# Second-phase mixing reworked: results written in place into the kept activations, work split again between tensor, vector and scalar engines, PSUM banks reassigned, Sinkhorn halves reordered

A Trainium2 kernel in raw Bass, reviewed for correctness before it was run.

## The reference

~~~python
import numpy as np
import jax
import jax.numpy as jnp
def _softmax(x, axis=-1):
    return jax.nn.softmax(x, axis=axis)
def _gelu(x):
    return jax.nn.gelu(x, approximate=True)
def _silu(x):
    return jax.nn.silu(x)
def _sigmoid(x):
    return jax.nn.sigmoid(x)
def _layernorm(x, axis=-1, eps=1e-05):
    m = jnp.mean(x, axis=axis, keepdims=True)
    v = jnp.var(x, axis=axis, keepdims=True)
    return (x - m) / jnp.sqrt(v + eps)
def _scatter_add(tgt, idx, src, axis=0):
    return tgt.at[idx].add(src)
def _segment_sum(src, seg, n):
    return jax.ops.segment_sum(src, seg, n)
kernel_name = 'mk_flamingo_gated_d1_seqx_r4_394ff0'
def setup_inputs(seed: int=0):
    np.random.seed(seed)
    _w = jnp.asarray
    def _rec_inputs():
        import jax
        import jax.numpy as jnp
        _rk = jax.random.key(seed)
        x = -0.0003929 + 0.9999 * jax.random.normal(jax.random.fold_in(_rk, 1), (16, 128, 1024), jnp.float32)
        _lenS = 128 - jax.random.randint(jax.random.fold_in(_rk, 7), (16,), 0, max(1, 128 // 4) + 1, jnp.int32)
        _lenS2 = 128 - jax.random.randint(jax.random.fold_in(_rk, 8), (16,), 0, max(1, 128 // 4) + 1, jnp.int32)
        _ctx_4096P = jax.random.normal(jax.random.fold_in(_rk, 11), (16, 16, 1024), jnp.float32)
        _ctx_4096c = jax.random.dirichlet(jax.random.fold_in(_rk, 511), 0.3 * jnp.ones((16,), jnp.float32), (16, 128))
        _ctx_4096t = jnp.einsum('bsk,bkd->bsd', _ctx_4096c, _ctx_4096P)
        _ctx_4096t = _ctx_4096t * jax.lax.rsqrt(jnp.mean(jnp.square(_ctx_4096t)) + 1e-12) * 0.953939
        ctx_4096 = 2.81802e-05 + 1.00001 * (_ctx_4096t + 0.3 * jax.random.normal(jax.random.fold_in(_rk, 611), (16, 128, 1024), jnp.float32))
        _g = jax.random.normal(jax.random.fold_in(_rk, 9001), (2, 1), jnp.float32)
        _g = jnp.sign(_g) * jnp.maximum(jnp.abs(_g), 1.0) + (_g == 0) * 1.0
        g_xattn = _g[0]
        g_ffn = _g[1]
        return (x, ctx_4096, g_xattn, g_ffn)
    x, ctx_4096, g_xattn, g_ffn = _rec_inputs()
    def _L0_xattn_setup():
        import jax, jax.numpy as jnp
        import numpy as np
        EPS = 1e-08
        def _cosine_sim(a, b):
            na = jnp.maximum(jnp.sqrt(jnp.sum(a * a, axis=1)), EPS)
            nb = jnp.maximum(jnp.sqrt(jnp.sum(b * b, axis=1)), EPS)
            return jnp.sum(a * b, axis=1) / (na * nb)
        key = jax.random.key(seed)
        k1, k2, k3 = jax.random.split(key, 3)
        B, C, T, O, K = (8, 128, 1024, 128, 3)
        feature = jax.random.normal(k1, (B, C, T), dtype=jnp.float32)
        embedding = jax.random.normal(k2, (B, C, T), dtype=jnp.float32)
        weight = jax.random.normal(k3, (O, C, K), dtype=jnp.float32) * 0.05
        return {'feature': feature, 'embedding': embedding, 'weight': weight}
    _L0_xattn_all = _L0_xattn_setup()
    _L0_xattn_in = {k: v for k, v in _L0_xattn_all.items() if k in ('weight',)}
    del _L0_xattn_all
    def _L0_ffn_setup():
        import jax, jax.numpy as jnp
        import numpy as np
        N_STREAMS = 4
        DIM = 256
        SINKHORN_ITERS = 50
        SINKHORN_TAU = 0.1
        RMS_EPS = 1.1920929e-07
        def sinkhorn_log(logits, num_iters=SINKHORN_ITERS, tau=SINKHORN_TAU):
            Z = logits / tau
            u0 = jnp.zeros(Z.shape[:-1], Z.dtype)
            v0 = jnp.zeros_like(u0)
            def step(carry, _):
                u, v = carry
                u = -jax.nn.logsumexp(Z + v[..., None, :], axis=-1)
                v = -jax.nn.logsumexp(Z + u[..., :, None], axis=-2)
                return ((u, v), None)
            (u, v), _ = jax.lax.scan(step, (u0, v0), None, length=num_iters)
            return jnp.exp(Z + u[..., :, None] + v[..., None, :])
        key = jax.random.key(seed)
        ks = jax.random.split(key, 6)
        B, T = (4, 512)
        n, C = (N_STREAMS, DIM)
        wd = n * C
        x = jax.random.normal(ks[0], (B, T, wd), dtype=jnp.float32)
        W_res = 0.01 * jax.random.normal(ks[1], (n * n, wd), dtype=jnp.float32)
        W_pre = 0.01 * jax.random.normal(ks[2], (n, wd), dtype=jnp.float32)
        W_post = 0.01 * jax.random.normal(ks[3], (n, wd), dtype=jnp.float32)
        H_res_base = jnp.full((n, n), -0.5, dtype=jnp.float32)
        H_res_base = H_res_base.at[jnp.arange(n), jnp.arange(n)].set(0.0)
        H_pre_base = jnp.zeros((n,), dtype=jnp.float32).at[0].set(1.0)
        H_post_base = jnp.zeros((n,), dtype=jnp.float32)
        gate = jnp.array([5.0], dtype=jnp.float32)
        W_branch = 1.0 / np.sqrt(C) * jax.random.normal(ks[4], (C, C), dtype=jnp.float32)
        return {'x': x, 'W_res': W_res, 'W_pre': W_pre, 'W_post': W_post, 'H_res_base': H_res_base, 'H_pre_base': H_pre_base, 'H_post_base': H_post_base, 'gate': gate, 'W_branch': W_branch}
    _L0_ffn_all = _L0_ffn_setup()
    _L0_ffn_in = {k: v for k, v in _L0_ffn_all.items() if k in ('W_res', 'W_pre', 'W_post', 'H_res_base', 'H_pre_base', 'H_post_base', 'gate', 'W_branch')}
    del _L0_ffn_all
    return {'x': x, 'ctx_4096': ctx_4096, 'g_xattn': g_xattn, 'g_ffn': g_ffn, 'L0_xattn_weight': _L0_xattn_in['weight'], 'L0_ffn_W_res': _L0_ffn_in['W_res'], 'L0_ffn_W_pre': _L0_ffn_in['W_pre'], 'L0_ffn_W_post': _L0_ffn_in['W_post'], 'L0_ffn_H_res_base': _L0_ffn_in['H_res_base'], 'L0_ffn_H_pre_base': _L0_ffn_in['H_pre_base'], 'L0_ffn_H_post_base': _L0_ffn_in['H_post_base'], 'L0_ffn_gate': _L0_ffn_in['gate'], 'L0_ffn_W_branch': _L0_ffn_in['W_branch']}
def reference(x, ctx_4096, g_xattn, g_ffn, L0_xattn_weight, L0_ffn_W_res, L0_ffn_W_pre, L0_ffn_W_post, L0_ffn_H_res_base, L0_ffn_H_pre_base, L0_ffn_H_post_base, L0_ffn_gate, L0_ffn_W_branch):
    import jax
    import jax.numpy as jnp
    def _L0_xattn_ref(feature, embedding, weight):
        import jax, jax.numpy as jnp
        import numpy as np
        EPS = 1e-08
        def _cosine_sim(a, b):
            na = jnp.maximum(jnp.sqrt(jnp.sum(a * a, axis=1)), EPS)
            nb = jnp.maximum(jnp.sqrt(jnp.sum(b * b, axis=1)), EPS)
            return jnp.sum(a * b, axis=1) / (na * nb)
        B, C, T = feature.shape
        O = weight.shape[0]
        K = 3
        emb_l = jnp.pad(embedding[:, :, :-1], ((0, 0), (0, 0), (1, 0)))
        emb_r = jnp.pad(embedding[:, :, 1:], ((0, 0), (0, 0), (0, 1)))
        sim = jnp.stack([_cosine_sim(embedding, emb_l), _cosine_sim(embedding, embedding), _cosine_sim(embedding, emb_r)], axis=1)
        att = jnp.repeat(sim, C, axis=1)
        f_pad = jnp.pad(feature, ((0, 0), (0, 0), (1, 1)))
        inp_unf = jnp.stack([f_pad[:, :, k:k + T] for k in range(K)], axis=2)
        inp_unf = inp_unf.reshape(B, C * K, T)
        w_flat = weight.reshape(O, C * K)
        out = jnp.einsum('bit,oi->bot', inp_unf * att, w_flat)
        return out
    def _L0_ffn_ref(x, W_res, W_pre, W_post, H_res_base, H_pre_base, H_post_base, gate, W_branch):
        import jax, jax.numpy as jnp
        import numpy as np
        N_STREAMS = 4
        DIM = 256
        SINKHORN_ITERS = 50
        SINKHORN_TAU = 0.1
        RMS_EPS = 1.1920929e-07
        def sinkhorn_log(logits, num_iters=SINKHORN_ITERS, tau=SINKHORN_TAU):
            Z = logits / tau
            u0 = jnp.zeros(Z.shape[:-1], Z.dtype)
            v0 = jnp.zeros_like(u0)
            def step(carry, _):
                u, v = carry
                u = -jax.nn.logsumexp(Z + v[..., None, :], axis=-1)
                v = -jax.nn.logsumexp(Z + u[..., :, None], axis=-2)
                return ((u, v), None)
            (u, v), _ = jax.lax.scan(step, (u0, v0), None, length=num_iters)
            return jnp.exp(Z + u[..., :, None] + v[..., None, :])
        B, T, nC = x.shape
        n = N_STREAMS
        C = nC // n
        x_norm = x * jax.lax.rsqrt(jnp.mean(x * x, axis=-1, keepdims=True) + RMS_EPS)
        H_res_logits = (x_norm @ W_res.T).reshape(B, T, n, n) + H_res_base
        H_pre_logits = x_norm @ W_pre.T + H_pre_base
        H_post_logits = x_norm @ W_post.T + H_post_base
        H_res = sinkhorn_log(H_res_logits)
        H_pre = jax.nn.softmax(H_pre_logits, axis=-1)
        H_post = jax.nn.softmax(H_post_logits, axis=-1)
        g = jax.nn.sigmoid(gate)[0]
        I = jnp.eye(n, dtype=H_res.dtype)
        H_res = (1.0 - g) * I + g * H_res
        x_streams = x.reshape(B, T, n, C)
        x_pre = jnp.einsum('btnc,btn->btc', x_streams, H_pre)
        y = x_pre @ W_branch
        x_mixed = jnp.einsum('btij,btjc->btic', H_res, x_streams)
        y_distributed = jnp.einsum('btc,btn->btnc', y, H_post)
        return (x_mixed + y_distributed).reshape(B, T, nC)
    x = x + jnp.tanh(g_xattn[0]) * _L0_xattn_ref(_layernorm(x, axis=-1), ctx_4096, L0_xattn_weight)
    x = x + jnp.tanh(g_ffn[0]) * _L0_ffn_ref(_layernorm(x, axis=-1), L0_ffn_W_res, L0_ffn_W_pre, L0_ffn_W_post, L0_ffn_H_res_base, L0_ffn_H_pre_base, L0_ffn_H_post_base, L0_ffn_gate, L0_ffn_W_branch)
    return x
_drawn_inputs = setup_inputs
def setup_inputs(seed=0):
    import zlib
    import numpy as np
    out = dict(_drawn_inputs(seed))
    spreads = {'L0_ffn_H_post_base': (0.0, 0.533)}
    factors = {}
    for name, (base, spread) in spreads.items():
        noise = np.random.default_rng([zlib.crc32(name.encode()), seed]).standard_normal(out[name].shape)
        drawn = base * np.exp(spread * noise) if base else spread * noise
        out[name] = jnp.asarray(drawn.astype(out[name].dtype))
    for name, factor in factors.items():
        out[name] = (out[name] * factor).astype(out[name].dtype)
    return out
~~~

## The kernel before

This version passed the check below.

Parts that the change does not touch are left out, as marked.

~~~python
from contextlib import ExitStack
import concourse.bass as bass
from concourse import mybir
F32 = mybir.dt.float32
BF16 = mybir.dt.bfloat16
ALU = mybir.AluOpType
ACT = mybir.ActivationFunctionType
AX = mybir.AxisListType
P = 128
TAPS = 3
DOTS = 2
PARTS = 3
LN_EPS = 1e-5
RMS_EPS = 1.1920929e-07
COS_EPS = 1e-8
SINKHORN_ITERS = 50
SINKHORN_TAU = 0.1
def at(b, k=1, plus=0):
    reg, off = b
    return reg * (2 * k) + (off * k + plus)
def exists(b, n):
    return not isinstance(b[0], int) or 0 <= b[1] < n
def reused(b, depth):
    return not isinstance(b[0], int) or b[1] >= depth
def ahead(eng, value):
    return value if isinstance(value, int) else eng.snap(value)
def first(b):
    return isinstance(b[0], int) and b[1] == 0
def later(b, d):
    return (b[0], b[1] + d)
def group_of(tap, c):
    return (TAPS * c + tap) // P
def build(nc, x, ctx4, g_xattn, g_ffn, weight, w_res, w_pre, w_post, res_base, pre_base, post_base, gate,
          w_branch, out):
    NB, C, T = x.shape
    NS = pre_base.shape[0]
    DC = T // NS
    NL = NS * NS + 2 * NS
    LP = 32
    NCH = T // P
    H = T // 2
    MIX = (NS + 1) * NS // 2
    MIXD = NS * NS // 2
    HB = NB // 2
    halves = (slice(0, HB), slice(HB, NB))
    HALFWAY = SINKHORN_ITERS // 2
    QW = T // 4
    assert C == P and H == 512 and NB % 2 == 0 and DC == 2 * P
    with ExitStack() as stack:
        def sb(name, shape, dt=F32):
            return stack.enter_context(nc.sbuf_tensor(name, shape, dt))
        def ps(name, shape, dt=F32):
            return stack.enter_context(nc.psum_tensor(name, shape, dt))
        def sem(name):
            return stack.enter_context(nc.semaphore(name))
        ident = sb("ident", [P, P])
        ident_b = sb("ident_b", [P, P], BF16)
        ones = sb("ones", [P, P])
        unit = sb("unit", [P, DOTS, 32])
        pick = sb("pick", [NCH * 9, NCH, 3], BF16)
# ... lines 61 to 65 left out
        wl = sb("wl", [P, NCH, LP])
        wb = sb("wb", [P, 2, DC])
        row = sb("row", [1, LP])
        crow = sb("crow", [P, LP])
# ... lines 70 to 86 left out
        eps = sb("eps", [P, 1])
        sumx = sb("sumx", [P, 1])
        nmean = [sb(f"nmean{s}", [P, 1]) for s in range(2)]
        ssq = sb("ssq", [P, 1])
        sdx = sb("sdx", [P, 1])
        rsx = sb("rsx", [P, 1])
        ws = [sb(f"ws{s}", [P, TAPS, P]) for s in range(2)]
        gs = [sb(f"gs{k}", [P, T]) for k in range(TAPS)]
        x2 = [sb(f"x2{s}", [P, T]) for s in range(2)]
        bn2 = sb("bn2", [P, NB, 2, 6])
        xt = sb("xt", [P, NCH, P])
        lgs = sb("lgs", [P, P])
        keep = sb("keep", [P, NB, T])
        mv = sb("mv", [P, NB, 2])
        raw = sb("raw", [P, NB, LP])
        ve = sb("ve", [P, NB])
        rstd = sb("rstd", [P, NB])
        rms = sb("rms", [P, NB])
        rs = sb("rs", [P, NB])
        mx = sb("mx", [P, NB, 2])
        logit = sb("logit", [P, NB, NL])
        tmp = sb("tmp", [P, NB, NL])
        z = sb("z", [P, NB, NS, NS])
        zm = sb("zm", [P, NB, NS])
        kk = sb("kk", [P, NB, NS, NS])
        kt = sb("kt", [P, NB, NS, NS])
        ssum = sb("ssum", [P, NB, NS])
        av = sb("av", [P, NB, NS])
        bv = sb("bv", [P, NB, NS])
        ln_ = sb("ln_", [P, NB, NS])
        aij = sb("aij", [P, NB, NS * NS])
        hpp = sb("hpp", [P, NB, 2, NS])
        hsum = sb("hsum", [P, NB, 2])
        bias = sb("bias", [P, NB])
        pbias = sb("pbias", [P, NB])
        coefs = sb("coefs", [P, NB, 32])
        om = [sb(f"om{s}", [P, T]) for s in range(2)]
        dg = [sb(f"dg{s}", [P, MIX, P]) for s in range(2)]
        xp = sb("xp", [P, DC])
        xpt = sb("xpt", [P, 2, P])
        ys = [sb(f"ys{s}", [P, DC]) for s in range(2)]
        DM = ps("DM", [P, 2, 512])
        ATT = [ps(f"ATT{k}", [P, 512]) for k in range(TAPS)]
        CV = [ps(f"CV{h}", [P, 512]) for h in range(2)]
        XT = ps("XT", [P, 512])
        DT = DM[:, 0]
        RP = DM[0:NCH * 9, 1, 3 * P:3 * P + P // 2].bitcast(BF16)
        LGP = XT[:, 0:P]
        LG = XT[:, 0:LP]
        names = """wlz cdma ident unit pick sel wnat wl1 wlt wlc wgt cro crs tan tanv wgv fld padz con
            sq pr dots dsb dT nm nq inv ww sims hi res mid split RP rr att g sumx mvx ssq sdx rsx ws conv x2
            bn2 mv XT xt LGP lgs LG raw v1 a1 v2 ch
            mix pre1 pre xpT xpt y ysb seen mixd som sxp dg mixt mixo"""
        S = {n: sem("s_" + n) for n in names.split()}
        ein = [sem(f"s_ein{s}") for s in range(2)]
        xin = [sem(f"s_xin{s}") for s in range(2)]
        kept = [sem(f"s_kept{s}") for s in range(2)]
        prod = [sem(f"s_prod{e}") for e in range(2)]
        sink = [sem(f"s_sink{e}") for e in range(2)]
        outd = [sem(f"s_outd{s}") for s in range(2)]
        block = stack.enter_context(nc.Block())
        def steps(eng, step):
            for t in range(-2, 2):
                step((0, t))
            with eng.Fori(1, NB // 2 - 1) as i:
                step((i, 0))
                step((i, 1))
            for t in range(NB - 2, NB + 1):
                step((0, t))
        @block.sync
        def _(sp):
            def load_e(b):
                n = ahead(sp, at(b))
                if reused(b, 2):
                    sp.wait_ge(S["sq"], at(b, 1, -1))
                    sp.wait_ge(S["pr"], at(b, 1, -1))
                sp.dma_start(es[b[1] % 2][:], ctx4[bass.ds(n, 1)].rearrange("a c t -> (a c) t")
                             ).then_inc(ein[b[1] % 2], 16)
            def load_x(b):
                sp.dma_start(xs[b[1] % 2][:], x[bass.ds(at(b), 1)].rearrange("a c t -> (a c) t")
                             ).then_inc(xin[b[1] % 2], 16)
            def keep_x2(b):
                n = ahead(sp, at(b))
                sp.wait_ge(S["x2"], at(b, 2, 2))
                sp.dma_start(keep[:, bass.ds(n, 1), :].rearrange("p a t -> p (a t)"), x2[b[1] % 2][:]
                             ).then_inc(kept[b[1] % 2], 16)
            def step(u):
                if exists(later(u, 3), NB):
                    load_e(later(u, 3))
                keep_x2(u)
                if exists(later(u, 2), NB):
                    load_x(later(u, 2))
            load_e((0, 0))
            load_x((0, 0))
            sp.dma_start(w_nat[:], weight.rearrange("o c k -> o (c k)")).then_inc(S["wnat"], 16)
            sp.dma_start(row[:, 0:16], res_base.rearrange("(a i) j -> a (i j)", a=1)).then_inc(S["cdma"], 16)
            sp.dma_start(row[:, 16:20], pre_base.rearrange("(a i) -> a i", a=1)).then_inc(S["cdma"], 16)
            sp.dma_start(row[:, 20:24], post_base.rearrange("(a i) -> a i", a=1)).then_inc(S["cdma"], 16)
            sp.dma_start(row[:, 24:25], g_xattn.rearrange("(a i) -> a i", a=1)).then_inc(S["cdma"], 16)
            sp.dma_start(row[:, 25:26], g_ffn.rearrange("(a i) -> a i", a=1)).then_inc(S["cdma"], 16)
            sp.dma_start(row[:, 26:27], gate.rearrange("(a i) -> a i", a=1)).then_inc(S["cdma"], 16)
            load_e((0, 1))
            load_x((0, 1))
            sp.wait_ge(S["wlz"], 1)
            sp.dma_start(wl_nat[0:16, :], w_res).then_inc(S["wl1"], 16)
            sp.dma_start(wl_nat[16:20, :], w_pre).then_inc(S["wl1"], 16)
            sp.dma_start(wl_nat[20:24, :], w_post).then_inc(S["wl1"], 16)
            sp.dma_start(wb[:], w_branch.rearrange("(k c) n -> c k n", c=P)).then_inc(S["wl1"], 16)
            load_e((0, 2))
            for u in range(0, 2):
                step((0, u))
            with sp.Fori(1, NB // 2 - 2) as i:
                step((i, 0))
                step((i, 1))
            for u in range(NB - 4, NB):
                step((0, u))
            def store(b):
                n = ahead(sp, at(b))
                sp.wait_ge(S["mixd"], at(b, MIXD, MIXD))
                sp.sem_inc(S["seen"], 1)
                sp.wait_ge(S["mixo"], at(b, 2, 2))
                sp.sem_inc(S["seen"], 1)
                sp.dma_start(out[bass.ds(n, 1)].rearrange("a c t -> (a c) t"), om[b[1] % 2][:]
                             ).then_inc(outd[b[1] % 2], 16)
            with sp.Fori(0, NB // 2) as i:
                store((i, 0))
                store((i, 1))
            for s in range(2):
                sp.wait_ge(outd[s], 16 * NB // 2)
        def coef(b, c, n=1):
            return coefs[:, bass.ds(at(b), 1), c:c + n].rearrange("p a l -> p (a l)")
        def x2_of(b, j):
            return keep[:, bass.ds(at(b), 1), j * DC:(j + 1) * DC].rearrange("p a t -> p (a t)")
        @block.gpsimd
        def _(pool):
            pool.memset(wl_nat[:], 0.0).then_inc(S["wlz"], 1)
            pool.memset(ident[:], 0.0).then_inc(S["ident"], 1)
            pool.memset(ones[:], 1.0).then_inc(S["ident"], 1)
            pool.wait_ge(S["ident"], 2)
            pool.affine_select(out=ident[:], in_=ident[:], compare_op=ALU.not_equal, fill=1.0, base=0,
                               pattern=[[-1, P]], channel_multiplier=1).then_inc(S["ident"], 1)
            pool.memset(unit[:], 0.0).then_inc(S["unit"], 1)
            pool.wait_ge(S["unit"], 1)
            for m in range(DOTS):
                pool.memset(unit[:, m, m:m + 1], 1.0).then_inc(S["unit"], 1)
# ... lines 232 to 251 left out
            def products(b):
                s = b[1] % 2
                pool.wait_ge(ein[s], at((b[0], b[1] // 2 * 2), 8, 16))
                if reused(b, 2):
                    pool.wait_ge(S["dots"], at(b, 1, -1))
                pool.tensor_tensor(pr[s][:, 1:T], es[s][:, 1:T], es[s][:, 0:T - 1], ALU.mult
                                   ).then_inc(S["pr"], 1)
            one3 = ones[:, 0:3 * NCH].rearrange("p (q m) -> p q m", m=3)
            def split3(b):
                pool.wait_ge(S["sims"], at(b, 2, 2))
                if reused(b, 1):
                    pool.wait_ge(S["RP"], at(b))
                pool.tensor_tensor(split[:, :, :, 0], sims[:], one3, ALU.mult).then_inc(S["hi"], 1)
# ... lines 265 to 271 left out
            def step(t):
                if exists(later(t, 2), NB):
                    products(later(t, 2))
                if exists(later(t, 1), NB):
                    split3(later(t, 1))
            steps(pool, step)
            pool.wait_ge(S["a1"], 5)
            def multiply(i):
                shape = [P, HB, NS, NS]
                for n in range(2):
                    for e, hs in enumerate(halves):
                        v = (bv, av)[n][:, hs]
                        v = v.unsqueeze(2 + n).broadcast_to(shape)
                        if n or not isinstance(i, int) or i:
                            pool.wait_ge(sink[e], i * 4 + 2 * n)
                        pool.tensor_tensor(kt[:, hs], kk[:, hs], v, ALU.mult).then_inc(prod[e], 1)
            def run(start, end, unroll):
                with pool.Fori(start, end, unroll) as i:
                    for u in range(unroll):
                        multiply(i + u)
            multiply(0)
            run(1, HALFWAY, 4)
            pool.wait_ge(S["a1"], 8)
            run(HALFWAY, SINKHORN_ITERS, 5)
            pool.wait_ge(S["v1"], 6)
            def diagonals(b):
                if reused(b, 2):
                    pool.wait_ge(S["mixt"], at(b, 1, -1))
                pool.tensor_tensor(dg[b[1] % 2][:], ident[:].unsqueeze(1).broadcast_to([P, MIX, P]),
                                   coef(b, MIX, MIX).unsqueeze(2).broadcast_to([P, MIX, P]), ALU.mult
                                   ).then_inc(S["dg"], 1)
            diagonals((0, 0))
            diagonals((0, 1))
            with pool.Fori(1, NB // 2) as i:
                diagonals((i, 0))
                diagonals((i, 1))
        @block.scalar
        def _(act):
            act.wait_ge(S["unit"], 2 + DOTS)
            act.wait_ge(S["ident"], 3)
            act.activation(ident_b[:], ident[:], ACT.Copy).then_inc(S["con"], 1)
            act.wait_ge(S["crs"], 1)
            act.activation(gt[:, 0:2], crow[:, 24:26], ACT.Tanh).then_inc(S["tan"], 1)
            act.activation(gt[:, 4:5], crow[:, 26:27], ACT.Exp, scale=-1.0).then_inc(S["tan"], 1)
            def square(b):
                s = b[1] % 2
                act.wait_ge(ein[s], at((b[0], b[1] // 2 * 2), 8, 16))
                if reused(b, 2):
                    act.wait_ge(S["dots"], at(b, 1, -1))
                act.activation(sq[s][:, 1:T + 1], es[s][:], ACT.Square).then_inc(S["sq"], 1)
            def dots_out(b):
                act.wait_ge(S["dots"], at(b, 1, 1))
                if reused(b, 1):
                    act.wait_ge(S["dT"], at(b))
                act.activation(dsb[:], DT[:, 0:QW + 2], ACT.Copy).then_inc(S["dsb"], 1)
            def mean_x(b):
# ... lines 328 to 330 left out
                act.wait_ge(S["sumx"], at(b, 1, 1))
                act.activation(nmean[s][:], sumx[:], ACT.Copy, scale=-1.0 / T).then_inc(S["mvx"], 1)
            def deviation_x(b):
                s = b[1] % 2
                act.wait_ge(S["mvx"], at(b, 1, 1))
                act.activation(unused[:], xs[s][:], ACT.Square, bias=nmean[s][:], accum_out=ssq[:]
                               ).then_inc(S["ssq"], 1)
                act.wait_ge(S["ssq"], at(b, 1, 1))
                if reused(b, 1):
                    act.wait_ge(S["rsx"], at(b))
                act.activation(sdx[:], ssq[:], ACT.Sqrt, bias=eps[:], scale=1.0 / T).then_inc(S["sdx"], 1)
            def sqrt_sims(b):
                act.wait_ge(S["nm"], at(b, 1, 1))
# ... lines 344 to 362 left out
            def step(t):
                f, n, l = later(t, 2), later(t, 1), later(t, -1)
                if exists(l, NB):
                    xt_out(l, 0)
# ... lines 367 to 395 left out
            act.activation(kk[:], z[:], ACT.Exp).then_inc(S["a1"], 1)
            act.wait_ge(S["v1"], 6)
            def branch_out(b):
                act.wait_ge(S["xpT"], at(b, 1, 1))
                act.activation(xpt[:], XT[:, 0:2 * P].rearrange("p (a c) -> p a c", a=2), ACT.Copy
                               ).then_inc(S["xpt"], 1)
            def y_out(b):
                act.wait_ge(S["y"], at(b, 1, 1))
                if reused(b, 2):
                    act.wait_ge(S["mixd"], at(b, MIXD, -MIXD))
                act.activation(ys[b[1] % 2][:], DT[:, 0:DC], ACT.Copy).then_inc(S["ysb"], 1)
            def start_streams(b):
                s = b[1] % 2
                if reused(b, 2):
                    act.wait_ge(outd[s], at((b[0], b[1] // 2 * 2), 8))
                for i in range(NS // 2):
                    act.activation(om[s][:, i * DC:(i + 1) * DC], x2_of(b, 0), ACT.Identity,
                                   bias=coef(b, 24 + i), scale=coef(b, 5 * i)).then_inc(S["som"], 1)
            def start_pre(b):
                if reused(b, 1):
                    act.wait_ge(S["xpT"], at(b))
                act.activation(xp[:], x2_of(b, 0), ACT.Identity, bias=coef(b, 28), scale=coef(b, 20)
                               ).then_inc(S["sxp"], 1)
            def mix_out(b):
                s = b[1] % 2
                act.wait_ge(S["mixt"], at(b, 1, 1))
                for n in range(NS // 2):
                    i = NS // 2 + n
                    act.activation(om[s][:, i * DC:(i + 1) * DC], CV[s][:, n * DC:(n + 1) * DC], ACT.Identity,
                                   bias=coef(b, 24 + i)).then_inc(S["mixo"], 1)
            def mstep(t):
                n, m = later(t, 1), later(t, 2)
                if exists(n, NB):
                    branch_out(n)
                if exists(m, NB):
                    start_pre(m)
                if exists(n, NB):
                    start_streams(n)
                    y_out(n)
                if exists(t, NB):
                    mix_out(t)
            act.wait_ge(kept[0], 16 * NB // 2)
            act.wait_ge(kept[1], 16 * NB // 2)
            start_pre((0, 0))
            for t in range(-1, 2):
                mstep((0, t))
            with act.Fori(1, NB // 2 - 1) as i:
                mstep((i, 0))
                mstep((i, 1))
            for t in range(NB - 2, NB):
                mstep((0, t))
        @block.tensor
        def _(pe):
            pe.wait_ge(S["ident"], 3)
            pe.wait_ge(S["cdma"], 6 * 16)
            pe.matmul(XT[:, 0:27], ones[0:1, :], row[0:1, 0:27], start=True, stop=True).then_inc(S["cro"], 1)
            pe.wait_ge(S["wnat"], 16)
            wv = w_nat[:].rearrange("o (c k) -> o k c", k=TAPS)
            for k in range(TAPS):
                pe.transpose(CV[0][:, k * P:(k + 1) * P], wv[:, k, :], ident[:]).then_inc(S["wgt"], 1)
            def logit_weights():
                pe.wait_ge(S["wl1"], 64)
                pe.wait_ge(S["crs"], 1)
                for j in range(NCH):
                    pe.transpose(XT[:, 64 + j * LP:64 + (j + 1) * LP], wl_nat[:, j * P:(j + 1) * P],
                                 ident[0:LP, 0:LP]).then_inc(S["wlt"], 1)
                pe.wait_ge(S["wlc"], 1)
                for j in range(NCH):
                    i = pe.matmul(XT[:, 0:LP], ones[:], wl[:, j, :], start=(j == 0), stop=(j == NCH - 1))
                i.then_inc(S["wlt"], 1)
            def dots(b):
                s = b[1] % 2
                pe.wait_ge(S["sq"], at(b, 1, 1))
                pe.wait_ge(S["pr"], at(b, 1, 1))
                if reused(b, 1):
                    pe.wait_ge(S["sims"], at(b, 2))
                for m, src in enumerate((sq, pr)):
                    for q in range(4):
                        i = pe.matmul(DT[32 * q:32 * q + 32, 0:QW + 2], unit[:, m, :],
                                      src[s][:, q * QW:(q + 1) * QW + 2], start=(m == 0),
                                      stop=(m == DOTS - 1), tile_position=(0, 32 * q))
                i.then_inc(S["dots"], 1)
            def dots_turn(b):
                pe.wait_ge(S["dsb"], at(b, 1, 1))
                if reused(b, 1):
                    pe.wait_ge(S["rr"], at(b))
                for r in range(2):
# ... lines 483 to 500 left out
            def conv(b, h, k):
# ... lines 502 to 504 left out
                if k == 0 and reused(b, 1):
                    pe.wait_ge(S["x2"], at(b, 2, h - 1))
                pe.wait_ge(S["g"], at(b, 6, 3 * h + k + 1))
                pe.matmul(CV[h][:], ws[s][:, k, :], gs[k][:, h * H:(h + 1) * H], start=(k == 0),
                          stop=(k == TAPS - 1)).then_inc(S["conv"], 1)
            def x2_turn(b, h):
                s = b[1] % 2
                pe.wait_ge(S["x2"], at(b, 2, 1 + h))
                if first(b) and h == 0:
                    pe.wait_ge(S["wlc"], 2)
# ... lines 515 to 574 left out
            def pre_turn(b):
                pe.wait_ge(S["pre"], at(b, NS - 1, NS - 1))
                if reused(b, 1):
                    pe.wait_ge(S["xpt"], at(b))
                for r in range(2):
                    i = pe.transpose(XT[:, r * P:(r + 1) * P], xp[:, r * P:(r + 1) * P], ident[:])
                i.then_inc(S["xpT"], 1)
            def branch(b):
                pe.wait_ge(S["xpt"], at(b, 1, 1))
                if reused(b, 1):
                    pe.wait_ge(S["ysb"], at(b))
                for r in range(2):
                    i = pe.matmul(DT[:, 0:DC], xpt[:, r, :], wb[:, r, :], start=(r == 0), stop=(r == 1))
                i.then_inc(S["y"], 1)
            def mix(b, n):
                s = b[1] % 2
                if n == 0:
                    pe.wait_ge(S["dg"], at(b, 1, 1))
                    if reused(b, 2):
                        pe.wait_ge(S["mixo"], at(b, 2, -2))
                for j in range(NS + 1):
                    if n == 0 and j == NS:
                        pe.wait_ge(S["ysb"], at(b, 1, 1))
                    i = pe.matmul(CV[s][:, n * DC:(n + 1) * DC], dg[s][:, n * (NS + 1) + j, :],
                                  x2_of(b, j) if j < NS else ys[s][:], start=(j == 0), stop=(j == NS))
                if n == NS // 2 - 1:
                    i.then_inc(S["mixt"], 1)
            def mstep(t):
                n = later(t, 1)
                if exists(n, NB):
                    pre_turn(n)
                if exists(t, NB):
                    mix(t, 0)
                if exists(n, NB):
                    branch(n)
                if exists(t, NB):
                    mix(t, 1)
            for s in range(2):
                pe.wait_ge(kept[s], 16 * NB // 2)
            for t in range(-1, 2):
                mstep((0, t))
            with pe.Fori(1, NB // 2 - 1) as i:
                mstep((i, 0))
                mstep((i, 1))
            for t in range(NB - 2, NB):
                mstep((0, t))
        @block.vector
        def _(dve):
            dve.wait_ge(S["pick"], 3)
            for k in range(TAPS):
                edges = [min(c for c in range(C) if group_of(k, c) == g) for g in range(3)] + [C]
                for g in range(3):
                    n = edges[g + 1] - edges[g]
                    dve.tensor_copy(sel[:, :, k, edges[g]:edges[g + 1]],
                                    pick[:, :, g:g + 1].broadcast_to([NCH * 9, NCH, n])
                                    ).then_inc(S["sel"], 1)
            dve.wait_ge(S["cro"], 1)
            dve.tensor_copy(crow[:, 0:27], XT[:, 0:27]).then_inc(S["crs"], 1)
            dve.wait_ge(S["tan"], 2)
            dve.wait_ge(S["wgt"], 3)
            dve.tensor_scalar(wg[:].rearrange("p k o -> p (k o)"), CV[0][:, 0:TAPS * P], gt[:, 0:1], None,
                              ALU.mult).then_inc(S["wgv"], 1)
            dve.tensor_scalar(gt[:, 5:6], gt[:, 4:5], 1.0, None, ALU.add).then_inc(S["tanv"], 1)
            dve.wait_ge(S["tanv"], 1)
            dve.reciprocal(gt[:, 2:3], gt[:, 5:6]).then_inc(S["tanv"], 1)
            dve.wait_ge(S["tanv"], 2)
            dve.tensor_scalar(gt[:, 3:4], gt[:, 2:3], -1.0, 1.0, ALU.mult, ALU.add).then_inc(S["tanv"], 1)
            dve.wait_ge(S["tanv"], 3)
            dve.wait_ge(S["wgv"], 1)
# ... lines 644 to 649 left out
            def scale_x(b, h, k):
                s = b[1] % 2
                lo, hi = h * H, (h + 1) * H
                t0, t1 = max(lo, 1 - k), min(hi, T + 1 - k)
                if h == 0 and k == 0:
                    dve.wait_ge(S["mvx"], at(b, 1, 1))
                dve.wait_ge(S["att"], at(b, 6, 3 * h + k + 1))
                if reused(b, 1):
                    dve.wait_ge(S["conv"], at(b, 6, 3 * h + k + 1 - 6))
                dve.scalar_tensor_tensor(out=gs[k][:, t0:t1], in0=xs[s][:, t0 + k - 1:t1 + k - 1],
                                         scalar=nmean[s][:], in1=ATT[k][:, t0 - lo:t1 - lo],
                                         op0=ALU.add, op1=ALU.mult).then_inc(S["g"], 1)
            def scale_w(b):
                s = b[1] % 2
# ... lines 664 to 693 left out
            def residual(b, h):
# ... lines 695 to 699 left out
                dve.tensor_tensor(x2[s][:, h * H:(h + 1) * H], CV[h][:], xs[s][:, h * H:(h + 1) * H], ALU.add
                                  ).then_inc(S["x2"], 1)
            def stats_x2(b, h):
                s = b[1] % 2
                dve.wait_ge(S["x2"], at(b, 2, 1 + h))
                dve.bn_stats(bn2[:, bass.ds(at(b), 1), h, :].rearrange("p a l -> p (a l)"),
                             x2[s][:, h * H:(h + 1) * H]).then_inc(S["bn2"], 1)
            def step(t):
                n, l = later(t, 1), later(t, -1)
# ... lines 709 to 739 left out
            def wide(a, n):
                return a.unsqueeze(2).broadcast_to([P, NB, n])
            dve.wait_ge(S["bn2"], 2 * NB)
            for b in range(NB):
# ... lines 744 to 746 left out
            mean, var = mv[:, :, 0], mv[:, :, 1]
            dve.tensor_scalar(ve[:], var, LN_EPS, None, ALU.add).then_inc(S["v1"], 1)
            dve.wait_ge(S["a1"], 1)
            link(dve.reciprocal(rstd[:], rstd[:]))
            link(dve.tensor_tensor(rms[:], rstd[:], rstd[:], ALU.mult))
            link(dve.tensor_tensor(rms[:], rms[:], var, ALU.mult))
            link(dve.tensor_scalar(rms[:], rms[:], RMS_EPS, None, ALU.add))
            dve.sem_inc(S["v1"], 1)
            link(dve.tensor_tensor(tmp[:], wsum[:, 0:NL].unsqueeze(1).broadcast_to([P, NB, NL]),
                                   wide(mean, NL), ALU.mult))
            link(dve.tensor_tensor(tmp[:], raw[:, :, 0:NL], tmp[:], ALU.subtract))
# ... lines 758 to 760 left out
            link(dve.tensor_tensor(tmp[:], tmp[:], wide(rs[:], NL), ALU.mult))
            link(dve.tensor_tensor(logit[:], tmp[:], crow[:, 0:NL].unsqueeze(1).broadcast_to([P, NB, NL]),
                                   ALU.add))
            pp = logit[:, :, 16:24].rearrange("p b (w n) -> p b w n", w=2)
            link(dve.tensor_reduce(mx[:], pp, AX.X, ALU.max))
            link(dve.tensor_tensor(hpp[:], pp, mx[:].unsqueeze(3).broadcast_to([P, NB, 2, NS]), ALU.subtract))
            link(dve.tensor_scalar(z[:].rearrange("p b i j -> p b (i j)"), logit[:, :, 0:16], 1.0 / SINKHORN_TAU,
                                   None, ALU.mult))
            link(dve.tensor_reduce(zm[:], z[:], AX.X, ALU.max))
            link(dve.tensor_tensor(z[:], z[:], zm[:].unsqueeze(3).broadcast_to([P, NB, NS, NS]), ALU.subtract))
            link(dve.tensor_reduce(zm[:], z[:].rearrange("p b i j -> p b j i"), AX.X, ALU.max))
            link(dve.tensor_tensor(z[:], z[:], zm[:].unsqueeze(2).broadcast_to([P, NB, NS, NS]), ALU.subtract))
            dve.sem_inc(S["v1"], 1)
            dve.wait_ge(S["a1"], 5)
            link(dve.tensor_reduce(hsum[:], hpp[:], AX.X, ALU.add))
            link(dve.reciprocal(hsum[:], hsum[:]))
            link(dve.tensor_tensor(hpp[:], hpp[:], hsum[:].unsqueeze(3).broadcast_to([P, NB, 2, NS]), ALU.mult))
            def iterate(i):
                for n in range(2):
                    for e, hs in enumerate(halves):
                        dve.wait_ge(prod[e], i * 2 + (n + 1))
                        w = kt[:, hs] if n == 0 else kt[:, hs].rearrange("p b i j -> p b j i")
                        dve.tensor_reduce(ssum[:, hs], w, AX.X, ALU.add).then_inc(sink[e], 1)
                    for e, hs in enumerate(halves):
                        dve.wait_ge(sink[e], i * 4 + (2 * n + 1))
                        dve.reciprocal((av, bv)[n][:, hs], ssum[:, hs]).then_inc(sink[e], 1)
            def run(start, end, unroll):
                with dve.Fori(start, end, unroll) as i:
                    for u in range(unroll):
                        iterate(i + u)
            iterate(0)
            run(1, HALFWAY, 4)
            for e in range(2):
                dve.wait_ge(sink[e], 4 * HALFWAY)
            dve.sem_inc(S["v1"], 1)
            dve.wait_ge(S["a1"], 7)
            link(dve.tensor_tensor(z[:], z[:], av[:].unsqueeze(3).broadcast_to([P, NB, NS, NS]), ALU.add))
            link(dve.tensor_tensor(z[:], z[:], ln_[:].unsqueeze(2).broadcast_to([P, NB, NS, NS]), ALU.add))
            link(dve.memset(bv[:], 1.0))
            dve.sem_inc(S["v1"], 1)
# ... lines 801 to 804 left out
            A4 = aij[:].rearrange("p b (i j) -> p b i j", i=NS)
            link(dve.tensor_tensor(kt[:], kk[:], av[:].unsqueeze(3).broadcast_to([P, NB, NS, NS]), ALU.mult))
            link(dve.tensor_tensor(A4, kt[:], bv[:].unsqueeze(2).broadcast_to([P, NB, NS, NS]), ALU.mult))
            link(dve.tensor_scalar(aij[:], aij[:], gt[:, 2:3], None, ALU.mult))
            link(dve.tensor_scalar(aij[:, :, 0:16:5], aij[:, :, 0:16:5], gt[:, 3:4], None, ALU.add))
            link(dve.tensor_scalar(rs[:], rstd[:], gt[:, 1:2], None, ALU.mult))
            link(dve.tensor_tensor(aij[:], aij[:], wide(rs[:], 16), ALU.mult))
            link(dve.tensor_reduce(zm[:], A4, AX.X, ALU.add))
            link(dve.tensor_tensor(zm[:], zm[:], wide(mean, NS), ALU.mult))
            c5 = coefs[:, :, 0:20].rearrange("p b (i j) -> p b i j", i=NS)
            link(dve.tensor_scalar(coefs[:, :, 24:28], zm[:], -1.0, None, ALU.mult))
            link(dve.tensor_copy(c5[:, :, :, 0:NS], A4))
            link(dve.tensor_scalar(coefs[:, :, 0:20:6], aij[:, :, 0:16:5], 1.0, None, ALU.add))
            link(dve.tensor_scalar(c5[:, :, :, NS], hpp[:, :, 1, :], gt[:, 1:2], None, ALU.mult))
            link(dve.tensor_tensor(coefs[:, :, 20:24], hpp[:, :, 0, :], wide(rstd[:], NS), ALU.mult))
            link(dve.tensor_reduce(pbias[:], coefs[:, :, 20:24], AX.X, ALU.add))
            link(dve.tensor_tensor(pbias[:], pbias[:], mean, ALU.mult))
            link(dve.tensor_scalar(coefs[:, :, 28], pbias[:], -1.0, None, ALU.mult))
            dve.sem_inc(S["v1"], 1)
            for s in range(2):
                dve.wait_ge(kept[s], 16 * NB // 2)
            def pre(b):
                for j in range(1, NS):
                    if j == 1:
                        dve.wait_ge(S["sxp"], at(b, 1, 1))
                    else:
                        dve.wait_ge(S["pre"], at(b, NS - 1, j - 1))
                    dve.scalar_tensor_tensor(out=xp[:], in0=x2_of(b, j), scalar=coef(b, 20 + j), in1=xp[:],
                                             op0=ALU.mult, op1=ALU.add).then_inc(S["pre"], 1)
            def mix(b):
                s = b[1] % 2
                for j in range(1, NS + 1):
                    for i in range(NS // 2):
                        if j == 1:
                            dve.wait_ge(S["som"], at(b, 2, i + 1))
                        else:
                            dve.wait_ge(S["mixd"], at(b, MIXD, 2 * (j - 2) + i + 1))
                        if j == NS and i == 0:
                            dve.wait_ge(S["ysb"], at(b, 1, 1))
                        o = om[s][:, i * DC:(i + 1) * DC]
                        src = x2_of(b, j) if j < NS else ys[s][:]
                        dve.scalar_tensor_tensor(out=o, in0=src, scalar=coef(b, 5 * i + j), in1=o,
                                                 op0=ALU.mult, op1=ALU.add).then_inc(S["mixd"], 1)
            pre((0, 0))
            pre((0, 1))
            mix((0, 0))
            with dve.Fori(1, NB // 2) as i:
                pre((i, 0))
                mix((i, -1))
                pre((i, 1))
                mix((i, 0))
            mix((0, NB - 1))
    return nc
_INS = ['x', 'ctx_4096', 'g_xattn', 'g_ffn', 'L0_xattn_weight', 'L0_ffn_W_res', 'L0_ffn_W_pre', 'L0_ffn_W_post',
        'L0_ffn_H_res_base', 'L0_ffn_H_pre_base', 'L0_ffn_H_post_base', 'L0_ffn_gate', 'L0_ffn_W_branch']
_OUTS = [((16, 128, 1024), 'float32')]
def kernel(**inputs):
    import numpy as _np
    import concourse.bacc as _bacc
    from concourse import mybir as _mybir
    from concourse.bass_utils import run_bass_kernel_spmd as _run
    nc = _bacc.Bacc("TRN2", target_bir_lowering=False, num_devices=1)
    arrays, args = {}, []
    for name in _INS:
        a = _np.ascontiguousarray(inputs[name])
        arrays[f"in_{name}_dram"] = a
        args.append(nc.dram_tensor(f"in_{name}_dram", a.shape, _mybir.dt.from_np(a.dtype), kind="ExternalInput").ap())
    for i, (shape, dtype) in enumerate(_OUTS):
        dt = _mybir.dt.from_np(_np.dtype(dtype))
        args.append(nc.dram_tensor(f"out_{i}_dram", shape, dt, kind="ExternalOutput").ap())
    build(nc, *args)
    r = _run(nc, [arrays], core_ids=[0])
    got = tuple(r.results[0][f"out_{i}_dram"] for i in range(len(_OUTS)))
    return got[0]
~~~

## The change

The separate output tiles `om` go away. `keep` grows by two slots, so that the result of batch b is written into the slot holding the residual of batch b-2, and the scalar engine no longer waits for output DMAs. One of the ten diagonal products moves from the tensor engine to the vector engine, the two matmul streams get their own PSUM banks, and the tensor, vector and scalar engines each follow one interleaved `mstep` schedule. The Sinkhorn loop takes the reciprocal of each half straight after its reduction.

~~~diff
--- before.py
+++ after.py
@@ -38,15 +38,16 @@
     NL = NS * NS + 2 * NS
     LP = 32
     NCH = T // P
     H = T // 2
-    MIX = (NS + 1) * NS // 2
-    MIXD = NS * NS // 2
+    HS = NS // 2
+    MIXT = (NS + 1) * HS - 1
+    MIXD = NS * HS + 1
     HB = NB // 2
     halves = (slice(0, HB), slice(HB, NB))
     HALFWAY = SINKHORN_ITERS // 2
     QW = T // 4
-    assert C == P and H == 512 and NB % 2 == 0 and DC == 2 * P
+    assert NS == 4 and C == P and H == 512 and NB % 2 == 0 and DC == 2 * P
     with ExitStack() as stack:
         def sb(name, shape, dt=F32):
             return stack.enter_context(nc.sbuf_tensor(name, shape, dt))
         def ps(name, shape, dt=F32):
@@ -95,9 +96,9 @@
         x2 = [sb(f"x2{s}", [P, T]) for s in range(2)]
         bn2 = sb("bn2", [P, NB, 2, 6])
         xt = sb("xt", [P, NCH, P])
         lgs = sb("lgs", [P, P])
-        keep = sb("keep", [P, NB, T])
+        keep = sb("keep", [P, NB + 2, T])
         mv = sb("mv", [P, NB, 2])
         raw = sb("raw", [P, NB, LP])
         ve = sb("ve", [P, NB])
         rstd = sb("rstd", [P, NB])
@@ -119,10 +120,9 @@
         hsum = sb("hsum", [P, NB, 2])
         bias = sb("bias", [P, NB])
         pbias = sb("pbias", [P, NB])
         coefs = sb("coefs", [P, NB, 32])
-        om = [sb(f"om{s}", [P, T]) for s in range(2)]
-        dg = [sb(f"dg{s}", [P, MIX, P]) for s in range(2)]
+        dg = [sb(f"dg{s}", [P, MIXT, P]) for s in range(2)]
         xp = sb("xp", [P, DC])
         xpt = sb("xpt", [P, 2, P])
         ys = [sb(f"ys{s}", [P, DC]) for s in range(2)]
         DM = ps("DM", [P, 2, 512])
@@ -132,8 +132,9 @@
         DT = DM[:, 0]
         RP = DM[0:NCH * 9, 1, 3 * P:3 * P + P // 2].bitcast(BF16)
         LGP = XT[:, 0:P]
         LG = XT[:, 0:LP]
+        MB = [CV, ATT[0:2]]
         names = """wlz cdma ident unit pick sel wnat wl1 wlt wlc wgt cro crs tan tanv wgv fld padz con
             sq pr dots dsb dT nm nq inv ww sims hi res mid split RP rr att g sumx mvx ssq sdx rsx ws conv x2
             bn2 mv XT xt LGP lgs LG raw v1 a1 v2 ch
             mix pre1 pre xpT xpt y ysb seen mixd som sxp dg mixt mixo"""
@@ -152,8 +153,14 @@
                 step((i, 0))
                 step((i, 1))
             for t in range(NB - 2, NB + 1):
                 step((0, t))
+        def coef(b, c, n=1):
+            return coefs[:, bass.ds(at(b), 1), c:c + n].rearrange("p a l -> p (a l)")
+        def x2_of(b, j):
+            return keep[:, bass.ds(at(b, 1, 2), 1), j * DC:(j + 1) * DC].rearrange("p a t -> p (a t)")
+        def out_of(b, i, n=1):
+            return keep[:, bass.ds(at(b), 1), i * DC:(i + n) * DC].rearrange("p a t -> p (a t)")
         @block.sync
         def _(sp):
             def load_e(b):
                 n = ahead(sp, at(b))
@@ -167,9 +174,9 @@
                              ).then_inc(xin[b[1] % 2], 16)
             def keep_x2(b):
                 n = ahead(sp, at(b))
                 sp.wait_ge(S["x2"], at(b, 2, 2))
-                sp.dma_start(keep[:, bass.ds(n, 1), :].rearrange("p a t -> p (a t)"), x2[b[1] % 2][:]
+                sp.dma_start(keep[:, bass.ds(n + 2, 1), :].rearrange("p a t -> p (a t)"), x2[b[1] % 2][:]
                              ).then_inc(kept[b[1] % 2], 16)
             def step(u):
                 if exists(later(u, 3), NB):
                     load_e(later(u, 3))
@@ -203,21 +210,17 @@
             def store(b):
                 n = ahead(sp, at(b))
                 sp.wait_ge(S["mixd"], at(b, MIXD, MIXD))
                 sp.sem_inc(S["seen"], 1)
-                sp.wait_ge(S["mixo"], at(b, 2, 2))
+                sp.wait_ge(S["mixo"], at(b, HS, HS))
                 sp.sem_inc(S["seen"], 1)
-                sp.dma_start(out[bass.ds(n, 1)].rearrange("a c t -> (a c) t"), om[b[1] % 2][:]
+                sp.dma_start(out[bass.ds(n, 1)].rearrange("a c t -> (a c) t"), out_of(b, 0, NS)
                              ).then_inc(outd[b[1] % 2], 16)
             with sp.Fori(0, NB // 2) as i:
                 store((i, 0))
                 store((i, 1))
             for s in range(2):
                 sp.wait_ge(outd[s], 16 * NB // 2)
-        def coef(b, c, n=1):
-            return coefs[:, bass.ds(at(b), 1), c:c + n].rearrange("p a l -> p (a l)")
-        def x2_of(b, j):
-            return keep[:, bass.ds(at(b), 1), j * DC:(j + 1) * DC].rearrange("p a t -> p (a t)")
         @block.gpsimd
         def _(pool):
             pool.memset(wl_nat[:], 0.0).then_inc(S["wlz"], 1)
             pool.memset(ident[:], 0.0).then_inc(S["ident"], 1)
@@ -295,11 +298,11 @@
             run(HALFWAY, SINKHORN_ITERS, 5)
             pool.wait_ge(S["v1"], 6)
             def diagonals(b):
                 if reused(b, 2):
-                    pool.wait_ge(S["mixt"], at(b, 1, -1))
-                pool.tensor_tensor(dg[b[1] % 2][:], ident[:].unsqueeze(1).broadcast_to([P, MIX, P]),
-                                   coef(b, MIX, MIX).unsqueeze(2).broadcast_to([P, MIX, P]), ALU.mult
+                    pool.wait_ge(S["mixt"], at(b, HS, -HS))
+                pool.tensor_tensor(dg[b[1] % 2][:], ident[:].unsqueeze(1).broadcast_to([P, MIXT, P]),
+                                   coef(b, HS * (NS + 1), MIXT).unsqueeze(2).broadcast_to([P, MIXT, P]), ALU.mult
                                    ).then_inc(S["dg"], 1)
             diagonals((0, 0))
             diagonals((0, 1))
             with pool.Fori(1, NB // 2) as i:
@@ -404,37 +407,36 @@
                 if reused(b, 2):
                     act.wait_ge(S["mixd"], at(b, MIXD, -MIXD))
                 act.activation(ys[b[1] % 2][:], DT[:, 0:DC], ACT.Copy).then_inc(S["ysb"], 1)
             def start_streams(b):
-                s = b[1] % 2
                 if reused(b, 2):
-                    act.wait_ge(outd[s], at((b[0], b[1] // 2 * 2), 8))
-                for i in range(NS // 2):
-                    act.activation(om[s][:, i * DC:(i + 1) * DC], x2_of(b, 0), ACT.Identity,
-                                   bias=coef(b, 24 + i), scale=coef(b, 5 * i)).then_inc(S["som"], 1)
+                    act.wait_ge(S["mixd"], at(b, MIXD, -MIXD))
+                    act.wait_ge(S["mixt"], at(b, HS, -HS))
+                for i in range(HS):
+                    act.activation(out_of(b, i), x2_of(b, 0), ACT.Identity, bias=coef(b, 24 + i),
+                                   scale=coef(b, (NS + 1) * i)).then_inc(S["som"], 1)
             def start_pre(b):
                 if reused(b, 1):
                     act.wait_ge(S["xpT"], at(b))
                 act.activation(xp[:], x2_of(b, 0), ACT.Identity, bias=coef(b, 28), scale=coef(b, 20)
                                ).then_inc(S["sxp"], 1)
-            def mix_out(b):
-                s = b[1] % 2
-                act.wait_ge(S["mixt"], at(b, 1, 1))
-                for n in range(NS // 2):
-                    i = NS // 2 + n
-                    act.activation(om[s][:, i * DC:(i + 1) * DC], CV[s][:, n * DC:(n + 1) * DC], ACT.Identity,
-                                   bias=coef(b, 24 + i)).then_inc(S["mixo"], 1)
+            def mix_out(b, n):
+                act.wait_ge(S["mixt"], at(b, HS, HS - n))
+                act.activation(out_of(b, HS + n), MB[n][b[1] % 2][:, 0:DC], ACT.Identity,
+                               bias=coef(b, 24 + HS + n)).then_inc(S["mixo"], 1)
             def mstep(t):
                 n, m = later(t, 1), later(t, 2)
-                if exists(n, NB):
+                if exists(t, NB):
+                    mix_out(t, 1)
+                if exists(n, NB):
+                    start_streams(n)
                     branch_out(n)
                 if exists(m, NB):
                     start_pre(m)
-                if exists(n, NB):
-                    start_streams(n)
+                if exists(t, NB):
+                    mix_out(t, 0)
+                if exists(n, NB):
                     y_out(n)
-                if exists(t, NB):
-                    mix_out(t)
             act.wait_ge(kept[0], 16 * NB // 2)
             act.wait_ge(kept[1], 16 * NB // 2)
             start_pre((0, 0))
             for t in range(-1, 2):
@@ -585,31 +587,33 @@
                     pe.wait_ge(S["ysb"], at(b))
                 for r in range(2):
                     i = pe.matmul(DT[:, 0:DC], xpt[:, r, :], wb[:, r, :], start=(r == 0), stop=(r == 1))
                 i.then_inc(S["y"], 1)
-            def mix(b, n):
-                s = b[1] % 2
-                if n == 0:
+            def mix(b, n, js):
+                s = b[1] % 2
+                if n == 1 and js[0] == 0:
                     pe.wait_ge(S["dg"], at(b, 1, 1))
-                    if reused(b, 2):
-                        pe.wait_ge(S["mixo"], at(b, 2, -2))
-                for j in range(NS + 1):
-                    if n == 0 and j == NS:
+                if js[0] == 0 and reused(b, 2):
+                    pe.wait_ge(S["mixo"], at(b, HS, -n))
+                last = NS - n
+                for j in js:
+                    if j == NS:
                         pe.wait_ge(S["ysb"], at(b, 1, 1))
-                    i = pe.matmul(CV[s][:, n * DC:(n + 1) * DC], dg[s][:, n * (NS + 1) + j, :],
-                                  x2_of(b, j) if j < NS else ys[s][:], start=(j == 0), stop=(j == NS))
-                if n == NS // 2 - 1:
+                    i = pe.matmul(MB[n][s][:, 0:DC], dg[s][:, n * (NS + 1) + j, :],
+                                  x2_of(b, j) if j < NS else ys[s][:], start=(j == 0), stop=(j == last))
+                if js[-1] == last:
                     i.then_inc(S["mixt"], 1)
             def mstep(t):
                 n = later(t, 1)
+                if exists(t, NB):
+                    mix(t, 1, range(NS))
+                    mix(t, 0, range(NS - 1))
                 if exists(n, NB):
                     pre_turn(n)
                 if exists(t, NB):
-                    mix(t, 0)
+                    mix(t, 0, range(NS - 1, NS + 1))
                 if exists(n, NB):
                     branch(n)
-                if exists(t, NB):
-                    mix(t, 1)
             for s in range(2):
                 pe.wait_ge(kept[s], 16 * NB // 2)
             for t in range(-1, 2):
                 mstep((0, t))
@@ -780,9 +784,8 @@
                     for e, hs in enumerate(halves):
                         dve.wait_ge(prod[e], i * 2 + (n + 1))
                         w = kt[:, hs] if n == 0 else kt[:, hs].rearrange("p b i j -> p b j i")
                         dve.tensor_reduce(ssum[:, hs], w, AX.X, ALU.add).then_inc(sink[e], 1)
-                    for e, hs in enumerate(halves):
                         dve.wait_ge(sink[e], i * 4 + (2 * n + 1))
                         dve.reciprocal((av, bv)[n][:, hs], ssum[:, hs]).then_inc(sink[e], 1)
             def run(start, end, unroll):
                 with dve.Fori(start, end, unroll) as i:
@@ -822,39 +825,46 @@
             link(dve.tensor_scalar(coefs[:, :, 28], pbias[:], -1.0, None, ALU.mult))
             dve.sem_inc(S["v1"], 1)
             for s in range(2):
                 dve.wait_ge(kept[s], 16 * NB // 2)
-            def pre(b):
+            def pre(b, j):
+                if j == 1:
+                    dve.wait_ge(S["sxp"], at(b, 1, 1))
+                else:
+                    dve.wait_ge(S["pre"], at(b, NS - 1, j - 1))
+                dve.scalar_tensor_tensor(out=xp[:], in0=x2_of(b, j), scalar=coef(b, 20 + j), in1=xp[:],
+                                         op0=ALU.mult, op1=ALU.add).then_inc(S["pre"], 1)
+            def mix(b, i, j):
+                if i > HS:
+                    dve.wait_ge(S["mixo"], at(b, HS, 1))
+                elif j == 1:
+                    dve.wait_ge(S["som"], at(b, HS, i + 1))
+                else:
+                    dve.wait_ge(S["mixd"], at(b, MIXD, HS * (j - 2) + i + 1))
+                if j == NS and i == 0:
+                    dve.wait_ge(S["ysb"], at(b, 1, 1))
+                o = out_of(b, i)
+                src = x2_of(b, j) if j < NS else ys[b[1] % 2][:]
+                dve.scalar_tensor_tensor(out=o, in0=src, scalar=coef(b, (NS + 1) * i + j), in1=o,
+                                         op0=ALU.mult, op1=ALU.add).then_inc(S["mixd"], 1)
+            def mstep(t):
+                n = later(t, 1)
                 for j in range(1, NS):
-                    if j == 1:
-                        dve.wait_ge(S["sxp"], at(b, 1, 1))
-                    else:
-                        dve.wait_ge(S["pre"], at(b, NS - 1, j - 1))
-                    dve.scalar_tensor_tensor(out=xp[:], in0=x2_of(b, j), scalar=coef(b, 20 + j), in1=xp[:],
-                                             op0=ALU.mult, op1=ALU.add).then_inc(S["pre"], 1)
-            def mix(b):
-                s = b[1] % 2
-                for j in range(1, NS + 1):
-                    for i in range(NS // 2):
-                        if j == 1:
-                            dve.wait_ge(S["som"], at(b, 2, i + 1))
-                        else:
-                            dve.wait_ge(S["mixd"], at(b, MIXD, 2 * (j - 2) + i + 1))
-                        if j == NS and i == 0:
-                            dve.wait_ge(S["ysb"], at(b, 1, 1))
-                        o = om[s][:, i * DC:(i + 1) * DC]
-                        src = x2_of(b, j) if j < NS else ys[s][:]
-                        dve.scalar_tensor_tensor(out=o, in0=src, scalar=coef(b, 5 * i + j), in1=o,
-                                                 op0=ALU.mult, op1=ALU.add).then_inc(S["mixd"], 1)
-            pre((0, 0))
-            pre((0, 1))
-            mix((0, 0))
-            with dve.Fori(1, NB // 2) as i:
-                pre((i, 0))
-                mix((i, -1))
-                pre((i, 1))
-                mix((i, 0))
-            mix((0, NB - 1))
+                    if exists(t, NB):
+                        for i in range(HS):
+                            mix(t, i, j)
+                    if exists(n, NB):
+                        pre(n, j)
+                if exists(t, NB):
+                    for i in (0, 1, HS + 1):
+                        mix(t, i, NS)
+            for t in range(-1, 2):
+                mstep((0, t))
+            with dve.Fori(1, NB // 2 - 1) as i:
+                mstep((i, 0))
+                mstep((i, 1))
+            for t in range(NB - 2, NB):
+                mstep((0, t))
     return nc
 _INS = ['x', 'ctx_4096', 'g_xattn', 'g_ffn', 'L0_xattn_weight', 'L0_ffn_W_res', 'L0_ffn_W_pre', 'L0_ffn_W_post',
         'L0_ffn_H_res_base', 'L0_ffn_H_pre_base', 'L0_ffn_H_post_base', 'L0_ffn_gate', 'L0_ffn_W_branch']
 _OUTS = [((16, 128, 1024), 'float32')]
~~~

## The check

The check is the build for the chip, then a run in the instruction-level simulator with its race detector on. The run must end, and the outputs must be finite and agree with the reference within bounds. The ways it can end:

A. it passes
B. a data race: two accesses to the same memory (SBUF, PSUM or DRAM) that nothing orders, a PSUM bank conflict among them
C. a semaphore race: a wait that different increments can meet, or an increment or clear that is not ordered with a wait and can change what the wait sees
D. deadlock or hang: instructions wait on each other for ever, whether the build finds the cycle, the simulator stops, or the run times out
E. NaN or inf turns up in an output or on the way
F. wrong values: finite, but they differ from the reference by more than the check allows
G. a read of memory that was never written or still holds another tile's data, or an access out of bounds
H. the build refuses the kernel: no space, an operand or instruction that the hardware rules do not allow, or a check of the builder such as low-precision accumulation
I. the chip stops the program with an error

## The review, before the run

Sizes: NB=16, NS=4, HS=2, MIXT=9, MIXD=9. `at(b,k,p)` equals k·b+p.

**In-place `keep` (highest risk).** `x2_of(b)` is slot b+2 and `out_of(b)` is slot b, so out(b) overwrites x2(b-2). The highest index is 17, inside NB+2=18.
- The first writer is `start_streams(b)`. It waits for `mixd` ≥ 9(b-1), which is all nine vector ops of b-2, and for `mixt` ≥ 2(b-1), which is both matmul groups of b-2.
- The scalar engine's own reads of x2(b-2) reach `mixd` through `som` and `sxp`. The `pre(b-2)` reads reach it through `pre`, `xpT` and `branch_out`.
- `mix_out(b,·)` and vector op i=3 come later still.
- Slots 0 and 1 held nothing before, and all four quarters are written before the store.
- No slot is rewritten after its store, so dropping the per-batch `outd` wait is sound. The final `outd` wait counts every store.
- The fill DMAs write `n + 2`. ACT, PE and DVE all wait for the full `kept` totals first.

**Counts.**
- `mixd`: j=1 gives 1,2; j=2 waits 1,2 and gives 3,4; j=3 waits 3,4 and gives 5,6; j=4 waits 5,6 and gives 7,8; the i=3 op gives 9. This matches MIXD.
- `mixt`: stream 1 closes first (2b+1, at j=3), then stream 0 (2b+2, at j=4). `mix_out` waits `HS - n`, which gives exactly those.
- `mixo`: n=1 first, then n=0. The vector op on quarter 3 waits 2b+1, and the store waits 2b+2.

**PE wait on `mixo`.** `at(b, HS, -n)` is 2b-1 or 2b, so it waits for batch b-1, although the bank was last used by b-2. This is stricter than needed, so it protects the bank; the question is a cycle.
- PE step t needs `mix_out(t-1,1)` and `mix_out(t-1,0)`, both in ACT step t-1.
- Those need PE step t-1 matmuls, `pre_turn(t)`, and `y_out(t-1)` from ACT step t-2.
- `start_streams(t)` in ACT step t-1 needs DVE step t-2, whose inputs come from ACT step t-2 or earlier.
- `pre_turn(t+1)` needs DVE `pre(t+1,3)`, which needs `start_streams(t)` and `start_pre(t+1)`, both in ACT step t-1.
- `branch(t+1)` needs `branch_out(t+1)`, which ACT issues before `mix_out(t,0)`.

Every dependency points backward, so there is no cycle. The ends t=-1, 0, 1, 14 and 15 are covered by `exists` and `reused`; the loops cover 2..13.

**PSUM.** Stream 0 uses CV[s] and stream 1 uses ATT[s], in separate banks. The stream 0 group stays open across `pre_turn`, but that writes XT, so no start flag clears its bits. Old ATT readers finished through `g`, old CV readers through `x2`. XT and DT reuse still waits on `xpt` and `ysb`.

**`ys` and `dg`.** `y_out(b)` waits for `mixd` 9(b-1); PE's read is covered by the earlier `mixt` wait in `start_streams(b)`. `diagonals(b)` waits for `mixt` 2(b-1).

**Values.** `dg` holds coefficients 10..18, and `n*(NS+1)+j` reaches index 8. Coefficient 19 is used by DVE op i=3, j=4 with `ys`, after the `ysb` wait made for i=0. Biases are 26 and 27. The algebra is unchanged.

**Sinkhorn.** `sink[e]` still steps 4i+1 to 4i+4. The reciprocal waits for its own reduction, and Pool still waits on the reciprocal. No cycle, no hazard.

**Space.** `keep` adds 8 KiB per partition, removing `om` frees 8 KiB, and `dg` shrinks by 1 KiB.

**Least trust.** `scalar_tensor_tensor` now has four register-addressed operands, and the store DMA has register addresses on both sides. Each kind of dynamic operand occurs elsewhere in some form, so a build refusal looks unlikely. A race detector that treated a dynamic access as the whole of `keep` would also object.

A 87%, B 4%, C 1%, D 2%, E 0.5%, F 2%, G 1%, H 2%, I 0.5%.
Forecast: A.

## The result

The version passed the check.

## Why

The run shown is one pass, and no variant with a part left out was run. The reasons below come from the code, and every slip named is **not run**.

**In-place `keep`.** `x2_of(b)` reads slot b+2 and `out_of(b)` writes slot b, so the result of b lands on the residual of b-2.
- The first writer, `start_streams(b)`, waits for `act.wait_ge(S["mixd"], at(b, MIXD, -MIXD))`, which is 9(b-1). That covers all nine vector ops of b-2.
- It also waits for `act.wait_ge(S["mixt"], at(b, HS, -HS))`, which is 2(b-1). That covers both matmul streams of b-2.
- Those two engines and ACT itself are the only readers of that residual.
- An offset of 1 in place of 2 would have broken this. `start_streams(b)` would then overwrite x2(b-1) while PE and DVE could still read it, because the waits reach only b-2.

**No per-batch wait on `outd`.** No slot is written again after its store. The store waits for `mixd` 9b+9 and `mixo` 2b+2, so all four quarters are complete by then.

**Semaphore units.** `mixt` and `mixo` rise by two per batch, and `mixd` by nine.
- DVE issues two ops for each of j=1..4, plus quarter 3 with `ys`, which makes MIXD = 9.
- Stream 1 closes at j=3 and stream 0 at j=4. `act.wait_ge(S["mixt"], at(b, HS, HS - n))` therefore gives 2b+1 for stream 1 and 2b+2 for stream 0.
- Had Pool's wait in `diagonals` kept the old `at(b, 1, -1)`, it would have asked for b-1 of a count that rises by two per batch. From b = 2, the first reuse, it would have let `dg` be overwritten under PE's reads.

**The product that moved.** `dg` holds coefficients 10..18. Coefficient 19 is applied on DVE by `mix(t, 3, NS)`, after `dve.wait_ge(S["mixo"], at(b, HS, 1))`. ACT has written quarter 3 by then, and `ys` is ready because the i=0 op has already waited on `ysb`.

**PSUM banks.** ACT may now read stream 1 while PE writes stream 0. The old code placed both in `CV[s]` but read only after both had ended. `MB = [CV, ATT[0:2]]` gives each stream its own bank. With both still in `CV[s]`, read and write could have met in one bank, which the Trainium skill's PSUM page describes as a collision.

**No deadlock.** Step t of PE waits for `mix_out(t-1, ·)`, in step t-1 of ACT. Within one step, the cross-engine order is:
- DVE's `pre(t+1, 3)` needs `start_streams(t)` and `start_pre(t+1)`, both in ACT step t-1.
- PE's `pre_turn(t+1)` follows it.
- ACT's `branch_out(t+1)` follows that.
- PE's `mix(t, 0, ...)` tail needs `ysb` of t, from ACT step t-1, and then frees `mix_out(t, 0)`.

Moving `mix_out(t, 0)` ahead of `branch_out(t+1)` would still be free of a cycle. Moving `start_streams(n)` after a wait that needs DVE's step n would not.

**Sinkhorn.** Each half still steps `sink[e]` by reduction then reciprocal. The reciprocal waits for its own reduction, and Pool waits on the matching count.

**Not settled.** The pass does not show which waits are necessary. The `mixo` wait in PE's `mix` reaches b-1, although the bank was last used by b-2. Nothing shown measures whether the new schedule is faster.

## On a chip

A simulator pass leaves timing open, and with it the gain of dropping the `outd` waits; nothing shown measures it. The Trainium skill's DMA page warns that partial counts on a semaphore shared by DMAs in flight prove nothing about which transfer landed. By the code, the changed phase waits on `kept` and `outd` only at their full totals, so that hazard does not touch the new part.

## The review in hindsight

The forecast was right. The deciding step was placing both views of `keep` on one slot scale ("out(b) overwrites x2(b-2)") and matching `mixd` ≥ 9(b-1) and `mixt` ≥ 2(b-1) against every reader of that slot. Counting `mixt`, `mixo` and `mixd` in their new units closed the second risk.

Two places were thinner than their conclusions. "Every dependency points backward" is loose, because some edges stay inside one step: `branch_out(t+1)` on ACT waits for `pre_turn(t+1)` in the same PE step, and `mix_out(t, 0)` for that step's stream 0. The review's bullets cover the second edge and give ACT's order of `branch_out(t+1)` before `mix_out(t, 0)`, but leave the first edge unstated. Both are safe because of the order of calls within each `mstep`.

The PSUM paragraph also gave no reason why the two streams need separate banks. The reason is that `mix_out(t, 1)` can read stream 1 while PE writes stream 0; the review says only that they are in separate banks.

Its least-trusted place, several register-addressed operands in one instruction, was a fair doubt. The code alone could not close it; the build and run did.

## What to carry to other kernels

When a result is written over an input that older batches still use, put both views on one slot scale, list every engine that reads the old contents, and check that the first writer waits for each of them and that every later writer is ordered behind those reads too. When a semaphore's increments per batch change, recompute every wait on it, including those on engines that otherwise look untouched. When an evacuation begins before the next matmul group ends and no wait orders the two, check that they use different PSUM banks, or at least different quadrants of one bank.
